# A change to a kernel

A Trainium2 kernel in Tile for eight cores. Each change is traced through the code before it is run; then its result is given, and at the end why.

## The inputs

From the reference program:

~~~python
kernel_name = 'mk_adj_preln_d2_adj_r2_2b9f6e'
~~~

The reference program's inputs, by name, type and shape, before any split over the cores:

~~~text
x: bfloat16 [3327, 256]
adj: bfloat16 [3327, 3327]
L0_gnn_W_sa: bfloat16 [256, 256]
L0_gnn_a_sa: bfloat16 [1, 512]
L0_gnn_W_gcnb: bfloat16 [256, 256]
L0_gnn_b_gcnb: bfloat16 [256]
L0_gnn_Wa: bfloat16 [1, 512]
L0_gnn_ba: bfloat16 [1]
L0_gnn_Wb: bfloat16 [1, 512]
L0_gnn_bb: bfloat16 [1]
L1_gnn_W: bfloat16 [256, 256]
L1_gnn_b: bfloat16 [256]
~~~

## The kernel

This version passes the check below.

~~~python
from concourse import mybir
import concourse.bass as bass
from concourse.masks import make_identity
BF = mybir.dt.bfloat16
F32 = mybir.dt.float32
U16 = mybir.dt.uint16
ALU = mybir.AluOpType
ACT = mybir.ActivationFunctionType
N = 3327
D = 256
R = 416
HX = 262
CH = [(0, 128), (128, 128), (256, 128), (384, 32)]
H1 = 256
W2 = R - H1
EPS = 1e-5
BIG = 32768.0
def input_shard_spec():
    return {}
def kernel(tc, ins, outs):
    with tc.sbuf_pool(name="sb", bufs=1) as sb, tc.psum_pool(name="ps", bufs=1) as ps, tc.manual_schedule():
        def group(name, w):
            return [sb.tile([128, 8, w], BF, name=f"{name}{c}", tag=f"{name}{c}") for c in range(3)] + [
                sb.tile([128, 2, w], BF, name=f"{name}3", tag=f"{name}3")]
        hg, h2g, og = group("hg", HX), group("h2g", D), group("og", D)
        with tc.collective(replica_groups=[list(range(8))], shared_outs=[t[:] for t in hg + h2g + og], sems=12) as cc:
            body(tc, ins, outs, sb, ps, cc, hg, h2g, og)
        out = outs[0]
        sp, act = tc.nc.sync, tc.nc.scalar
        for c in range(3):
            sp.dma_start(out=out[0:7 * R, :].rearrange("(r l) f -> l r f", l=R)[c * 128:(c + 1) * 128],
                         in_=og[c][:, 0:7, :])
            act.dma_start(out=out[2911 + c * 128:2911 + (c + 1) * 128, :], in_=og[c][:, 7, :])
        for r in range(8):
            o = r * R + 384 - (r == 7)
            act.dma_start(out=out[o:o + 32, :].rearrange("(t p) f -> p t f", t=2),
                          in_=og[3][r * 16:(r + 1) * 16, :, :])
def body(tc, ins, outs, sb, ps, cc, hg, h2g, og):
    nc = tc.nc
    x, adj = ins["x"], ins["adj"]
    pe, dve, act, pool, sp = nc.tensor, nc.vector, nc.scalar, nc.gpsimd, nc.sync
    def S(shape, dt, name, tag=None):
        return sb.tile(shape, dt, name=name, tag=tag or name)
    def P(shape, dt, tag, bufs=1):
        return ps.tile(shape, dt, name=f"p_{tag}", tag=tag, bufs=bufs)
    def TR(shape, dt=F32):
        return P(shape, dt, "tr", 3)
    pid = sp.partition_id()
    base = nc.s_assert_within(sp.snap(pid * R - (pid + 1) // 8), 0, N - R,
                               skip_runtime_bounds_check_because="pid is in range(8)")
    rows = S([12, 128], BF, "rows")
    act.dma_start(out=rows[0:4, :], in_=ins["L0_gnn_a_sa"][0, :].rearrange("(q p) -> q p", p=128))
    wsa = S([128, 2, D], BF, "wsa")
    act.dma_start(out=wsa[:], in_=ins["L0_gnn_W_sa"].rearrange("(k p) o -> p k o", p=128))
    act.dma_start(out=rows[4:8, :], in_=ins["L0_gnn_Wa"][0, :].rearrange("(q p) -> q p", p=128))
    act.dma_start(out=rows[8:12, :], in_=ins["L0_gnn_Wb"][0, :].rearrange("(q p) -> q p", p=128))
    dum = S([1, 1], F32, "dum")
    dve.memset(dum[:], 0.0)
    act.activation(dum[:], dum[:], ACT.Exp)
    xo = S([128, 4, D], BF, "xo")
    sp.dma_start(out=xo[:, 0:3, :], in_=x[bass.ds(base, 384), :].rearrange("(c p) f -> p c f", p=128))
    sp.dma_start(out=xo[:32, 3, :], in_=x[bass.ds(base + 384, 32), :])
    A = [S([104, 4, 832], BF, f"A{b}") for b in range(4)]
    pool.memset(A[3][:, :, R:R + 1], 0.0)
    def load_adj(b):
        segs = [(0, 832 * b, 832)] if b < 3 else [(0, 2496, 416), (417, 2912, 415)]
        for o, s, n in segs:
            sp.dma_start(out=A[b][:, :, o:o + n],
                         in_=adj[bass.ds(base, R), s:s + n].rearrange("(c p) f -> p c f", p=104))
    load_adj(0)
    load_adj(1)
    wb = S([128, 2, 258], BF, "wb")
    brow = S([1, 258], BF, "brow")
    w1 = S([128, 2, D], BF, "w1")
    b1bc = S([128, D], BF, "b1bc")
    def late_loads():
        load_adj(2)
        load_adj(3)
        sp.dma_start(out=wb[:, :, 0:D], in_=ins["L0_gnn_W_gcnb"].rearrange("(k p) o -> p k o", p=128))
        sp.dma_start(out=brow[:, 0:D], in_=ins["L0_gnn_b_gcnb"][:].rearrange("(a f) -> a f", a=1))
        sp.dma_start(out=brow[:, D:D + 1], in_=ins["L0_gnn_ba"][:].rearrange("(a f) -> a f", a=1))
        sp.dma_start(out=brow[:, D + 1:D + 2], in_=ins["L0_gnn_bb"][:].rearrange("(a f) -> a f", a=1))
        sp.dma_start(out=w1[:], in_=ins["L1_gnn_W"].rearrange("(k p) o -> p k o", p=128))
        sp.dma_start(out=b1bc[:], in_=ins["L1_gnn_b"][:].partition_broadcast(128))
    ident = S([128, 128], BF, "ident")
    make_identity(nc, ident[:])
    identf = S([128, 128], F32, "identf")
    make_identity(nc, identf[:])
    ones = S([128, 1], BF, "ones")
    pool.memset(ones[:], 1.0)
    onesf = S([128, 1], F32, "onesf")
    pool.memset(onesf[:], 1.0)
    one_row = S([1, 128], BF, "one_row")
    pool.memset(one_row[:], 1.0)
    zrow = S([1, 512], BF, "zrow")
    pool.memset(zrow[:], 0.0)
    mhalf = S([128, 4], F32, "mhalf")
    pool.memset(mhalf[:], -0.5)
    hx = S([128, 4, HX], BF, "hx")
    pool.memset(hx[:, :, D:D + 2], 1.0)
    def zero_bank(t):
        pe.matmul(t, zrow[:, 0:128], zrow[:], start=True, stop=False, skip_group_check=True)
    rt = TR([128, 12], BF)
    pe.transpose(rt[:], rows[:], ident[:12, :12])
    rc = S([128, 12], BF, "rc")
    dve.tensor_copy(rc[:], rt[:])
    wT = S([128, 2, D], BF, "wT")
    wtp = TR([128, 2, D], BF)
    for oc in range(2):
        for k in range(2):
            pe.transpose(wtp[:, oc, k * 128:(k + 1) * 128], wsa[:, k, oc * 128:(oc + 1) * 128], ident[:])
    dve.tensor_copy(wT[:], wtp[:])
    abc = S([128, 4, 128], BF, "abc")
    act.copy(abc[:], rc[:, 0:4].unsqueeze(2).to_broadcast([128, 4, 128]))
    vps = TR([128, 2, D])
    for s in range(2):
        for oc in range(2):
            pe.matmul(vps[:, s, :], abc[:, 2 * s + oc, :], wT[:, oc, :], start=(oc == 0), stop=(oc == 1))
    vbc = S([128, 2, D], F32, "vbc")
    act.copy(vbc[:], vps[:])
    xn = S([128, 4, D], F32, "xn")
    scr = S([128, D], F32, "scr")
    st = S([128, 4, 6], F32, "st")
    mv = S([128, 4, 2], F32, "mv")
    dve.memset(mv[:], 1.0)
    rstd = S([128, 4], F32, "rstd")
    nmr = S([128, 4], F32, "nmr")
    sl = S([128, 4], F32, "sl")
    dve.memset(sl[:], 0.0)
    sr = S([128, 4], F32, "sr")
    ve = S([128, 4], F32, "ve")
    def stats(cs):
        for c in cs:
            n = CH[c][1]
            dve.bn_stats(st[:n, c, :], xo[:n, c, :])
        for c in cs:
            n = CH[c][1]
            dve.bn_aggr(mv[:n, c, :], st[:n, c, :])
        lo, hi = cs[0], cs[-1] + 1
        dve.tensor_scalar(ve[:, lo:hi], mv[:, lo:hi, 1], EPS, None, op0=ALU.add)
        pool.tensor_tensor(rstd[:, lo:hi], ve[:, lo:hi], mhalf[:, lo:hi], op=ALU.pow)
    def shift(lo, hi):
        dve.scalar_tensor_tensor(nmr[:, lo:hi], mv[:, lo:hi, 0], -1.0, rstd[:, lo:hi], op0=ALU.mult, op1=ALU.mult)
    def normed(c, eng):
        n = CH[c][1]
        cs = slice(c, c + 1)
        eng.tensor_scalar(xn[:n, c, :], xo[:n, c, :], rstd[:n, cs], nmr[:n, cs], op0=ALU.mult, op1=ALU.add)
    def relu1(c):
        n = CH[c][1]
        cs = slice(c, c + 1)
        act.activation(hx[:n, c, 0:D], xo[:n, c, :], ACT.Relu, bias=nmr[:n, cs], scale=rstd[:n, cs])
    def right_score(c):
        n = CH[c][1]
        cs = slice(c, c + 1)
        dve.scalar_tensor_tensor(scr[:n, :], xn[:n, c, :], 0.0, vbc[:n, 1, :], op0=ALU.max, op1=ALU.mult,
                                 accum_out=sr[:n, cs])
    def right_score_out(c):
        n = CH[c][1]
        cs = slice(c, c + 1)
        dve.tensor_scalar(hx[:n, c, D + 2:D + 4].bitcast(F32), sr[:n, cs], -0.99, None, op0=ALU.mult)
        act.activation(hx[:n, c, D + 4:D + 6].bitcast(F32), sr[:n, cs], ACT.Exp, scale=-0.01)
    def left_score(c):
        n = CH[c][1]
        dve.scalar_tensor_tensor(scr[:n, :], xn[:n, c, :], 0.0, vbc[:n, 0, :], op0=ALU.max, op1=ALU.mult,
                                 accum_out=sl[:n, c:c + 1])
    def bcast(cc, dst, src, c, sem):
        if c < 3:
            inc = cc.remote_dma_broadcast_einops(dst[c][:].bitcast(U16), src[:, c, :].bitcast(U16), remote_sem=sem,
                                                 repeat="R p f -> S p R f")
        else:
            inc = cc.remote_dma_broadcast_einops(dst[3][:].bitcast(U16).rearrange("p t f -> p (t f)"),
                                                 src[:32, 3, :].bitcast(U16),
                                                 remote_sem=sem, repeat="R (t p) f -> S (R p) (t f)",
                                                 sizes=dict(t=2))
        cc.wait_inc(sem, inc, acquire=[dst[c][:]])
    sems = cc.sems
    wg = S([128, 2, 2], BF, "wg")
    def gate_weights():
        dve.tensor_copy(wb[:, :, D], rc[:, 4:6])
        dve.tensor_copy(wb[:, :, D + 1], rc[:, 8:10])
        dve.tensor_copy(wg[:, :, 0], rc[:, 6:8])
        dve.tensor_copy(wg[:, :, 1], rc[:, 10:12])
    prs = {}
    for b in range(4):
        for c in range(3):
            prs[(b, c)] = [(2 * b, c), (2 * b + 1, c)]
    prs[(None, 3)] = [(0, 3), (1, 3)]
    Ar = S([104, 4, 2, 8, 16], BF, "Ar")
    def gather_rem(b):
        src = A[b][:].rearrange("i c (r l) -> i c r l", l=R)
        for t in range(2):
            lo = 384 + 16 * t
            pool.tensor_copy(Ar[:, :, t, 2 * b:2 * b + 2, :], src[:, :, :, lo:lo + 16])
    adjT, mT = {}, {}
    seq = [(b, c) for b in range(4) for c in range(3)] + [(None, 3)]
    tps = {}
    def transp(p):
        key = seq[p]
        b = key[0]
        tp = TR([128, 2, 512], BF)
        for k, (r, c) in enumerate(prs[key]):
            for ci in range(4):
                if c < 3:
                    off = (r % 2) * R + c * 128
                    src = A[b][:, ci, off:off + 128]
                else:
                    src = Ar[:, ci, r, :, :].rearrange("i r l -> i (r l)")
                pe.transpose(tp[:, k, ci * 104:(ci + 1) * 104], src, ident[:104, :104])
        tps[p] = tp
    def evac(p, eng):
        at = S([128, 2, R], BF, f"adjT{p}")
        if eng is act:
            act.copy(at[:], tps[p][:, :, 0:R])
        else:
            dve.tensor_copy(at[:], tps[p][:, :, 0:R])
        adjT[seq[p]] = at
    def mask(p):
        mt = S([128, 2, R], BF, f"mT{p}")
        dve.tensor_scalar(mt[:], adjT[seq[p]][:], 0.0, -BIG, op0=ALU.is_equal, op1=ALU.mult)
        mT[seq[p]] = mt
    cu = S([128, 4], F32, "cu")
    sln = S([128, R], F32, "sln")
    def left_rows():
        slp = TR([128, R])
        for c, (o, n) in enumerate(CH):
            pe.matmul(slp[:, o:o + n], sl[:n, c:c + 1].to_broadcast([n, 128]), identf[:n, :n], start=True, stop=True)
        act.mul(sln[:], slp[:], -0.99)
        act.activation(cu[:], sl[:], ACT.Exp, scale=0.01)
    hT = S([128, 2, R], BF, "hT")
    def own_hT():
        tp = TR([128, 2, 512], BF)
        for d in range(2):
            for c, (o, n) in enumerate(CH):
                pe.transpose(tp[:, d, o:o + n], hx[:n, c, d * 128:(d + 1) * 128], ident[:n, :n])
        act.copy(hT[:], tp[:, :, 0:R])
    bank = {}
    for t in ("A1", "A2", "E2"):
        bank[t] = P([128, 512], F32, t)
        zero_bank(bank[t][:])
    after_sends = S([32, 1], F32, "after_sends")
    stats([0])
    stats([1, 2, 3])
    transp(0)
    shift(0, 1)
    normed(0, dve)
    relu1(0)
    right_score(0)
    evac(0, act)
    shift(1, 4)
    right_score_out(0)
    normed(1, pool)
    bcast(cc, hg, hx, 0, sems[0])
    relu1(1)
    left_score(0)
    right_score(1)
    normed(2, pool)
    relu1(2)
    right_score_out(1)
    transp(1)
    normed(3, pool)
    bcast(cc, hg, hx, 1, sems[1])
    left_score(1)
    right_score(2)
    relu1(3)
    right_score_out(2)
    bcast(cc, hg, hx, 2, sems[2])
    right_score(3)
    transp(2)
    right_score_out(3)
    bcast(cc, hg, hx, 3, sems[3])
    sp.dma_start(out=after_sends[:], in_=hx[0:32, 3, D + 4:D + 6].bitcast(F32))
    late_loads()
    left_score(2)
    left_score(3)
    evac(1, act)
    transp(3)
    left_rows()
    evac(2, act)
    transp(4)
    evac(3, dve)
    mask(0)
    mask(1)
    mask(2)
    own_hT()
    evac(4, act)
    gather_rem(0)
    gather_rem(1)
    transp(5)
    evac(5, dve)
    mask(3)
    hv = [S([128, 8, 258], BF, f"hv{c}") for c in range(3)] + [S([128, 2, 258], BF, "hv3")]
    A1 = bank["A1"][:].rearrange("p (d n) -> p d n", d=2)
    A2 = bank["A2"][:, 0:2 * W2].rearrange("p (d n) -> p d n", d=2)
    E1 = [P([128, 512], F32, f"E1{c}") for c in range(2)]
    E2 = bank["E2"][:, 0:2 * W2].rearrange("p (d n) -> p d n", d=2)
    T2 = bank["E2"][:, 2 * W2:3 * W2]
    e1, e2 = {}, {}
    ws = {}
    def scores(s, lo, n):
        key = seq[s]
        w = sb.tile([128, 2, n], F32, name="w", tag=f"w{lo}", bufs=2)
        for k, (r, c) in enumerate(prs[key]):
            dve.scalar_tensor_tensor(w[:, k, :], sln[:, lo:lo + n], hg[c][:, r, D + 2:D + 4].bitcast(F32),
                                     mT[key][:, k, lo:lo + n], op0=ALU.add, op1=ALU.min)
        ws[(s, lo)] = w
    def weights(s, lo, n, store):
        e = sb.tile([128, 2, n], BF, name="e", tag=f"e{lo}", bufs=5 if lo == 0 else 9)
        act.activation(e[:], ws[(s, lo)][:], ACT.Exp)
        store[s] = e
    def values(s):
        for r, c in prs[seq[s]]:
            pool.tensor_scalar(hv[c][:, r, :], hg[c][:, r, 0:258], hg[c][:, r, D + 4:D + 6].bitcast(F32), 1.0,
                               op0=ALU.mult, op1=ALU.mult)
    def agg_a(s, dst, lo, n):
        key = seq[s]
        for k, (r, c) in enumerate(prs[key]):
            for d in range(2):
                pe.matmul(dst[:, d, :], hg[c][:, r, d * 128:(d + 1) * 128], adjT[key][:, k, lo:lo + n],
                          start=False, stop=False, skip_group_check=True)
    def agg_e1(s):
        for k, (r, c) in enumerate(prs[seq[s]]):
            for i in range(2):
                pe.matmul(E1[i][:, 0:258], e1[s][:, k, i * 128:(i + 1) * 128], hv[c][:, r, :],
                          start=(s == 0 and k == 0), stop=(s == 12 and k == 1))
    def agg_e2(s):
        for k, (r, c) in enumerate(prs[seq[s]]):
            for d in range(2):
                pe.matmul(E2[:, d, :], hv[c][:, r, d * 128:(d + 1) * 128], e2[s][:, k, :],
                          start=False, stop=False, skip_group_check=True)
    def sum_e2(ss):
        g = 0
        for s in ss:
            for k, (r, c) in enumerate(prs[seq[s]]):
                pe.matmul(T2[32 * g:32 * g + 1, :], hv[c][:, r, D:D + 1], e2[s][:, k, :],
                          start=False, stop=False, skip_group_check=True, tile_position=(0, 32 * g))
                g += 1
    AT = S([128, 2, R], BF, "AT")
    x05 = S([128, 4, D], F32, "x05")
    t1 = S([128, 4, D], F32, "t1")
    g = S([128, 4, 2], F32, "g")
    ET = S([128, 2, R], BF, "ET")
    x1 = S([128, 4, D], F32, "x1")
    y = S([128, 4, D], F32, "y")
    h2 = S([128, 4, D], BF, "h2")
    st2 = S([128, 4, 6], F32, "st2")
    mv2 = S([128, 4, 2], F32, "mv2")
    ve2 = S([128, 4], F32, "ve2")
    rs2 = S([128, 4], F32, "rs2")
    nm2 = S([128, 4], F32, "nm2")
    ca = S([128, 4], F32, "ca")
    gate_weights()
    def gcn_branch(c):
        o, n = CH[c]
        xb = TR([128, 258])
        for d in range(2):
            pe.matmul(xb[:n, :], AT[:, d, o:o + n], wb[:, d, :], start=(d == 0), stop=False, skip_group_check=True)
        pe.matmul(xb[:n, :], one_row[:, :n], brow[:], start=False, stop=False, skip_group_check=True)
        for d in range(2):
            pe.matmul(xb[:n, D:D + 2], hT[:, d, o:o + n], wg[:, d, :], start=False, stop=(d == 1),
                      skip_group_check=True)
        act.activation(g[:n, c, :], xb[:n, D:D + 2], ACT.Tanh, scale=0.5)
        dve.tensor_scalar(g[:n, c, :], g[:n, c, :], 0.5, 0.5, op0=ALU.mult, op1=ALU.add)
        dve.tensor_scalar(t1[:n, c, :], xb[:n, 0:D], g[:n, c, 1:2], None, op0=ALU.mult)
    def gate(c, total):
        n = CH[c][1]
        cs = slice(c, c + 1)
        dve.scalar_tensor_tensor(ca[:n, cs], cu[:n, cs], EPS, total, op0=ALU.mult, op1=ALU.add)
        dve.reciprocal(ca[:n, cs], ca[:n, cs])
        dve.tensor_tensor(ca[:n, cs], g[:n, c, 0:1], ca[:n, cs], op=ALU.mult)
    def attn_branch(c):
        o, n = CH[c]
        cs = slice(c, c + 1)
        xa = TR([128, D])
        for d in range(2):
            pe.matmul(xa[:n, :], ET[:, d, o:o + n], wsa[:, d, :], start=(d == 0), stop=(d == 1))
        dve.scalar_tensor_tensor(y[:n, c, :], xa[:n, :], ca[:n, cs], t1[:n, c, :], op0=ALU.mult, op1=ALU.add)
        act.activation(y[:n, c, :], y[:n, c, :], ACT.Tanh, scale=0.5)
    def norm2(c):
        n = CH[c][1]
        cs = slice(c, c + 1)
        dve.scalar_tensor_tensor(x1[:n, c, :], y[:n, c, :], 0.5, x05[:n, c, :], op0=ALU.mult, op1=ALU.add)
        dve.bn_stats(st2[:n, c, :], x1[:n, c, :])
        dve.bn_aggr(mv2[:n, c, :], st2[:n, c, :])
        dve.tensor_scalar(ve2[:n, cs], mv2[:n, c, 1:2], EPS, None, op0=ALU.add)
        pool.tensor_tensor(rs2[:n, cs], ve2[:n, cs], mhalf[:n, 0:1], op=ALU.pow)
    def norm2_apply(c):
        n = CH[c][1]
        cs = slice(c, c + 1)
        dve.scalar_tensor_tensor(nm2[:n, cs], mv2[:n, c, 0:1], -1.0, rs2[:n, cs], op0=ALU.mult, op1=ALU.mult)
        act.activation(h2[:n, c, :], x1[:n, c, :], ACT.Relu, bias=nm2[:n, cs], scale=rs2[:n, cs])
        bcast(cc, h2g, h2, c, sems[4 + c])
    LAG = 3
    n2, m2 = 0, 0
    def half2_scores():
        nonlocal n2
        if n2 < 13:
            scores(n2, H1, W2)
            n2 += 1
    def half2_weights():
        nonlocal m2
        if m2 < n2:
            weights(m2, H1, W2, e2)
            m2 += 1
    for s in range(13 + LAG):
        p = s + 6
        if p == 10:
            gather_rem(2)
        if p == 12:
            gather_rem(3)
        if s < 13:
            scores(s, 0, H1)
            values(s)
        if p < 13:
            transp(p)
        if s < 13:
            agg_a(s, A1, 0, H1)
        if s >= 1 and s < 14:
            weights(s - 1, 0, H1, e1)
        if p < 13:
            evac(p, dve if p % 2 else act)
        if p - 2 < 13:
            mask(p - 2)
        if s >= 4:
            half2_weights()
            if n2 < 9:
                half2_scores()
        if s == 12:
            act.copy(AT[:, :, 0:H1], A1)
        if s >= LAG:
            agg_e1(s - LAG)
    pool.tensor_scalar(x05[:, 0:2, :], xo[:, 0:2, :], 0.5, 1.0, op0=ALU.add, op1=ALU.mult)
    esb = S([128, 2, D], BF, "esb")
    act.copy(esb[:, 0, :], E1[0][:, 0:D])
    dve.tensor_copy(esb[:, 1, :], E1[1][:, 0:D])
    gcn_branch(0)
    gcn_branch(1)
    for c in range(2):
        gate(c, E1[c][:, D:D + 1])
    def a2e2(s):
        half2_weights()
        half2_scores()
        if s < 13:
            agg_a(s, A2, H1, W2)
        if s >= LAG:
            agg_e2(s - LAG)
            if (s - LAG) % 2 == 1:
                sum_e2([s - LAG - 1, s - LAG])
            elif s - LAG == 12:
                sum_e2([12])
    for s in range(2):
        a2e2(s)
    for c in range(2):
        tp = TR([128, 2, 128], BF)
        for d in range(2):
            pe.transpose(tp[:, d, :], esb[:, c, d * 128:(d + 1) * 128], ident[:])
        if c == 0:
            act.copy(ET[:, :, 0:128], tp[:])
        else:
            dve.tensor_copy(ET[:, :, 128:256], tp[:])
    for s in range(2, 5):
        a2e2(s)
    attn_branch(0)
    attn_branch(1)
    norm2(0)
    norm2(1)
    for s in range(5, 10):
        a2e2(s)
    norm2_apply(0)
    norm2_apply(1)
    pool.tensor_scalar(x05[:, 2:3, :], xo[:, 2:3, :], 0.5, 1.0, op0=ALU.add, op1=ALU.mult)
    pool.tensor_scalar(x05[:32, 3:4, :], xo[:32, 3:4, :], 0.5, 1.0, op0=ALU.add, op1=ALU.mult)
    for s in range(10, 13):
        a2e2(s)
    act.copy(AT[:, :, H1:R], A2)
    for s in range(13, 13 + LAG):
        a2e2(s)
    t2s = S([128, W2], F32, "t2s")
    act.copy(ET[:, :, H1:R], E2)
    dve.tensor_copy(t2s[:], T2)
    gcn_branch(2)
    gcn_branch(3)
    for c in (2, 3):
        o, n = CH[c]
        tcol = TR([128, 1])
        pe.matmul(tcol[:n, :], t2s[:, o - H1:o - H1 + n], onesf[:], start=True, stop=True)
        gate(c, tcol[:n, :])
    attn_branch(2)
    attn_branch(3)
    dp = TR([128, 512])
    zero_bank(dp[:])
    for q in range(0, 13, 2):
        gi = 0
        for s in seq[q:q + 2]:
            for k in range(2):
                pe.matmul(dp[32 * gi:32 * gi + 1, 0:R], ones[:], mT[s][:, k, :], start=False, stop=False,
                          skip_group_check=True, tile_position=(0, 32 * gi))
                gi += 1
    norm2(2)
    norm2(3)
    norm2_apply(2)
    norm2_apply(3)
    degr = S([128, R], F32, "degr")
    act.mul(degr[:], dp[:, 0:R], 1.0 / BIG)
    deg = S([128, 4], F32, "deg")
    dinv = S([128, 4], F32, "dinv")
    deg1 = S([128, 4], F32, "deg1")
    dg = S([128, 4, 128], BF, "dg")
    dcol = TR([128, 4])
    for c, (o, n) in enumerate(CH):
        pe.matmul(dcol[:n, c:c + 1], degr[:, o:o + n], onesf[:], start=True, stop=True)
    for c, (o, n) in enumerate(CH):
        cs = slice(c, c + 1)
        dve.tensor_scalar(deg[:n, cs], dcol[:n, cs], 26.0 * 128.0, 1.0, op0=ALU.add, op1=ALU.max)
        dve.reciprocal(dinv[:n, cs], deg[:n, cs])
        dve.tensor_scalar(deg1[:n, cs], deg[:n, cs], 1.0, None, op0=ALU.add)
        pool.tensor_scalar(dg[:n, c, :n], ident[:n, :n], deg1[:n, cs], 1.0, op0=ALU.mult, op1=ALU.mult)
    CT = S([128, 2, R], BF, "CT")
    ob = S([128, 4, D], BF, "ob")
    z = S([128, 4, D], F32, "z", "xn")
    HALF = [(0, H1), (H1, R)]
    C = [[P([128, 512], F32, t) for t in tt] for tt in (("A1", "E10"), ("E11", "A2"))]
    seq2 = [(b, c) for c in range(3) for b in range(4)] + [(None, 3)]
    def agg2(hf, s, k, start=False, stop=False):
        lo, hi = HALF[hf]
        r, c = prs[seq2[s]][k]
        for d in range(2):
            pe.matmul(C[hf][d][:, 0:hi - lo], h2g[c][:, r, d * 128:(d + 1) * 128], adjT[seq2[s]][:, k, lo:hi],
                      start=start, stop=stop, skip_group_check=True)
    def own2(hf):
        lo, hi = HALF[hf]
        for c in (2 * hf, 2 * hf + 1):
            o, n = CH[c]
            for d in range(2):
                pe.matmul(C[hf][d][:, o - lo:o - lo + n], h2[:n, c, d * 128:(d + 1) * 128], dg[:n, c, :n],
                          start=False, stop=False, skip_group_check=True)
    for s in range(8):
        for k in range(2):
            for hf in range(2):
                agg2(hf, s, k, start=(s == 0 and k == 0))
    own2(0)
    own2(1)
    for hf, (lo, hi) in enumerate(HALF):
        for s in range(8, 13):
            for k in range(2):
                agg2(hf, s, k, stop=(s == 12))
        act.copy(CT[:, 0, lo:hi], C[hf][0][:, 0:hi - lo])
        dve.tensor_copy(CT[:, 1, lo:hi], C[hf][1][:, 0:hi - lo])
        if hf == 0:
            continue
        for c in range(4):
            o, n = CH[c]
            zp = TR([128, D])
            for d in range(2):
                pe.matmul(zp[:n, :], CT[:, d, o:o + n], w1[:, d, :], start=(d == 0), stop=(d == 1))
            dve.scalar_tensor_tensor(z[:n, c, :], zp[:n, :], dinv[:n, c:c + 1], b1bc[:n, :],
                                     op0=ALU.mult, op1=ALU.add)
            dve.scalar_tensor_tensor(ob[:n, c, :], z[:n, c, :], 0.0, x1[:n, c, :], op0=ALU.max, op1=ALU.add)
            bcast(cc, og, ob, c, sems[8 + c])
~~~

## The check

Each version is built for the chip and then run in the instruction-level simulator with its race detector on. The run must end, and the outputs must be finite and agree with the reference within bounds. A version can fail by a data race, a semaphore race, a deadlock, NaN or inf, wrong values, a read of memory that it has not written, or a refusal by the build. The simulator fills memory that was never written with NaN and refuses most reads of bytes that still belong to an earlier tile. Tile gives a tile its slot at its first write; tiles of one tag take their slots in the order in which the code first writes them, while other ready work may be reordered; a deadlock over slots is found when the kernel is built. The race detector takes semaphore waits and drains, with what follows from them, as order. Queue order serves between TensorE's matmuls and transposes, except in the row-tile case below; on another engine it does not order a compute instruction's write after an earlier compute instruction's read, whatever the distance. It also counts as data races, when nothing orders them, two engines on one PSUM bank and 32-partition quadrant, reads included; two matmuls from different row tiles of one tiling mode into one bank and quadrant; and two Pool instructions in which different Q7 cores both read or both write the same 16 partitions, the cores being counted from each operand's start partition. A wait on an engine's compute instruction covers its earlier compute instructions. Most reads of SBUF or PSUM bytes last written under another tensor's name are refused, padding included.

## Change 1, to the kernel above

~~~diff
--- before.py
+++ after.py
@@ -69,12 +69,12 @@
                          in_=adj[bass.ds(base, R), s:s + n].rearrange("(c p) f -> p c f", p=104))
     load_adj(0)
     load_adj(1)
+    load_adj(2)
     wb = S([128, 2, 258], BF, "wb")
     brow = S([1, 258], BF, "brow")
     w1 = S([128, 2, D], BF, "w1")
     b1bc = S([128, D], BF, "b1bc")
     def late_loads():
-        load_adj(2)
         load_adj(3)
         sp.dma_start(out=wb[:, :, 0:D], in_=ins["L0_gnn_W_gcnb"].rearrange("(k p) o -> p k o", p=128))
         sp.dma_start(out=brow[:, 0:D], in_=ins["L0_gnn_b_gcnb"][:].rearrange("(a f) -> a f", a=1))
@@ -130,9 +130,13 @@
     sr = S([128, 4], F32, "sr")
     ve = S([128, 4], F32, "ve")
     def stats(cs):
+        bstats(cs)
+        astats(cs)
+    def bstats(cs):
         for c in cs:
             n = CH[c][1]
             dve.bn_stats(st[:n, c, :], xo[:n, c, :])
+    def astats(cs):
         for c in cs:
             n = CH[c][1]
             dve.bn_aggr(mv[:n, c, :], st[:n, c, :])
@@ -192,7 +196,7 @@
             lo = 384 + 16 * t
             pool.tensor_copy(Ar[:, :, t, 2 * b:2 * b + 2, :], src[:, :, :, lo:lo + 16])
     adjT, mT = {}, {}
-    seq = [(b, c) for b in range(4) for c in range(3)] + [(None, 3)]
+    seq = [(b, c) for c in range(3) for b in range(3)] + [(3, c) for c in range(3)] + [(None, 3)]
     tps = {}
     def transp(p):
         key = seq[p]
@@ -221,14 +225,14 @@
     cu = S([128, 4], F32, "cu")
     sln = S([128, R], F32, "sln")
     def left_rows():
-        slp = TR([128, R])
+        slp = P([128, 512], F32, "E10")
         for c, (o, n) in enumerate(CH):
             pe.matmul(slp[:, o:o + n], sl[:n, c:c + 1].to_broadcast([n, 128]), identf[:n, :n], start=True, stop=True)
-        act.mul(sln[:], slp[:], -0.99)
+        act.mul(sln[:], slp[:, 0:R], -0.99)
         act.activation(cu[:], sl[:], ACT.Exp, scale=0.01)
     hT = S([128, 2, R], BF, "hT")
     def own_hT():
-        tp = TR([128, 2, 512], BF)
+        tp = P([128, 2, 512], BF, "E11")
         for d in range(2):
             for c, (o, n) in enumerate(CH):
                 pe.transpose(tp[:, d, o:o + n], hx[:n, c, d * 128:(d + 1) * 128], ident[:n, :n])
@@ -239,55 +243,63 @@
         zero_bank(bank[t][:])
     after_sends = S([32, 1], F32, "after_sends")
     stats([0])
-    stats([1, 2, 3])
-    transp(0)
+    bstats([1, 2])
     shift(0, 1)
     normed(0, dve)
     relu1(0)
     right_score(0)
-    evac(0, act)
+    right_score_out(0)
+    bstats([3])
+    astats([1, 2, 3])
+    transp(0)
+    transp(3)
+    bcast(cc, hg, hx, 0, sems[0])
     shift(1, 4)
-    right_score_out(0)
     normed(1, pool)
-    bcast(cc, hg, hx, 0, sems[0])
     relu1(1)
     left_score(0)
     right_score(1)
+    right_score_out(1)
     normed(2, pool)
     relu1(2)
-    right_score_out(1)
-    transp(1)
-    normed(3, pool)
     bcast(cc, hg, hx, 1, sems[1])
     left_score(1)
     right_score(2)
+    right_score_out(2)
+    normed(3, pool)
     relu1(3)
-    right_score_out(2)
     bcast(cc, hg, hx, 2, sems[2])
     right_score(3)
-    transp(2)
     right_score_out(3)
     bcast(cc, hg, hx, 3, sems[3])
     sp.dma_start(out=after_sends[:], in_=hx[0:32, 3, D + 4:D + 6].bitcast(F32))
     late_loads()
+    evac(0, act)
+    transp(6)
     left_score(2)
     left_score(3)
+    evac(3, act)
+    transp(1)
+    left_rows()
+    evac(6, dve)
+    mask(0)
     evac(1, act)
-    transp(3)
-    left_rows()
-    evac(2, act)
     transp(4)
-    evac(3, dve)
-    mask(0)
-    mask(1)
-    mask(2)
-    own_hT()
-    evac(4, act)
     gather_rem(0)
     gather_rem(1)
+    own_hT()
+    transp(7)
+    evac(4, dve)
+    mask(1)
+    evac(7, act)
+    transp(2)
+    evac(2, dve)
+    mask(2)
     transp(5)
-    evac(5, dve)
-    mask(3)
+    evac(5, act)
+    transp(8)
+    evac(8, act)
+    gather_rem(2)
     hv = [S([128, 8, 258], BF, f"hv{c}") for c in range(3)] + [S([128, 2, 258], BF, "hv3")]
     A1 = bank["A1"][:].rearrange("p (d n) -> p d n", d=2)
     A2 = bank["A2"][:, 0:2 * W2].rearrange("p (d n) -> p d n", d=2)
@@ -344,6 +356,7 @@
     h2 = S([128, 4, D], BF, "h2")
     st2 = S([128, 4, 6], F32, "st2")
     mv2 = S([128, 4, 2], F32, "mv2")
+    pool.memset(mv2[:], 1.0)
     ve2 = S([128, 4], F32, "ve2")
     rs2 = S([128, 4], F32, "rs2")
     nm2 = S([128, 4], F32, "nm2")
@@ -375,21 +388,25 @@
             pe.matmul(xa[:n, :], ET[:, d, o:o + n], wsa[:, d, :], start=(d == 0), stop=(d == 1))
         dve.scalar_tensor_tensor(y[:n, c, :], xa[:n, :], ca[:n, cs], t1[:n, c, :], op0=ALU.mult, op1=ALU.add)
         act.activation(y[:n, c, :], y[:n, c, :], ACT.Tanh, scale=0.5)
-    def norm2(c):
-        n = CH[c][1]
-        cs = slice(c, c + 1)
-        dve.scalar_tensor_tensor(x1[:n, c, :], y[:n, c, :], 0.5, x05[:n, c, :], op0=ALU.mult, op1=ALU.add)
-        dve.bn_stats(st2[:n, c, :], x1[:n, c, :])
-        dve.bn_aggr(mv2[:n, c, :], st2[:n, c, :])
-        dve.tensor_scalar(ve2[:n, cs], mv2[:n, c, 1:2], EPS, None, op0=ALU.add)
-        pool.tensor_tensor(rs2[:n, cs], ve2[:n, cs], mhalf[:n, 0:1], op=ALU.pow)
-    def norm2_apply(c):
-        n = CH[c][1]
-        cs = slice(c, c + 1)
-        dve.scalar_tensor_tensor(nm2[:n, cs], mv2[:n, c, 0:1], -1.0, rs2[:n, cs], op0=ALU.mult, op1=ALU.mult)
-        act.activation(h2[:n, c, :], x1[:n, c, :], ACT.Relu, bias=nm2[:n, cs], scale=rs2[:n, cs])
-        bcast(cc, h2g, h2, c, sems[4 + c])
-    LAG = 3
+    def norm2(lo, hi):
+        for c in range(lo, hi):
+            n = CH[c][1]
+            dve.scalar_tensor_tensor(x1[:n, c, :], y[:n, c, :], 0.5, x05[:n, c, :], op0=ALU.mult, op1=ALU.add)
+            dve.bn_stats(st2[:n, c, :], x1[:n, c, :])
+        for c in range(lo, hi):
+            n = CH[c][1]
+            dve.bn_aggr(mv2[:n, c, :], st2[:n, c, :])
+        dve.tensor_scalar(ve2[:, lo:hi], mv2[:, lo:hi, 1], EPS, None, op0=ALU.add)
+        pool.tensor_tensor(rs2[:, lo:hi], ve2[:, lo:hi], mhalf[:, lo:hi], op=ALU.pow)
+    def norm2_apply(lo, hi):
+        dve.scalar_tensor_tensor(nm2[:, lo:hi], mv2[:, lo:hi, 0], -1.0, rs2[:, lo:hi], op0=ALU.mult, op1=ALU.mult)
+        for c in range(lo, hi):
+            n = CH[c][1]
+            cs = slice(c, c + 1)
+            act.activation(h2[:n, c, :], x1[:n, c, :], ACT.Relu, bias=nm2[:n, cs], scale=rs2[:n, cs])
+            bcast(cc, h2g, h2, c, sems[4 + c])
+    LAG = 2
+    W2_EARLY = 6
     n2, m2 = 0, 0
     def half2_scores():
         nonlocal n2
@@ -401,54 +418,49 @@
         if m2 < n2:
             weights(m2, H1, W2, e2)
             m2 += 1
-    for s in range(13 + LAG):
-        p = s + 6
-        if p == 10:
-            gather_rem(2)
-        if p == 12:
+    late_t = {4: 9, 5: 10, 6: 11, 8: 12}
+    for s in range(13):
+        scores(s, 0, H1)
+        if s + 3 < 13 and s + 3 < 9 or s >= 7 and s + 2 < 13:
+            mask(s + 3 if s + 3 < 9 else s + 2)
+        if s == 7:
             gather_rem(3)
-        if s < 13:
-            scores(s, 0, H1)
-            values(s)
-        if p < 13:
-            transp(p)
-        if s < 13:
-            agg_a(s, A1, 0, H1)
-        if s >= 1 and s < 14:
+        values(s)
+        if s in late_t:
+            transp(late_t[s])
+        agg_a(s, A1, 0, H1)
+        if s >= 1:
             weights(s - 1, 0, H1, e1)
-        if p < 13:
-            evac(p, dve if p % 2 else act)
-        if p - 2 < 13:
-            mask(p - 2)
-        if s >= 4:
+        if s in late_t:
+            evac(late_t[s], act if s < 8 else dve)
+        if s >= 7:
             half2_weights()
-            if n2 < 9:
+            if n2 < W2_EARLY:
                 half2_scores()
-        if s == 12:
-            act.copy(AT[:, :, 0:H1], A1)
         if s >= LAG:
             agg_e1(s - LAG)
+    weights(12, 0, H1, e1)
+    act.copy(AT[:, :, 0:H1], A1)
+    agg_a(0, A2, H1, W2)
+    agg_a(1, A2, H1, W2)
+    agg_e1(11)
+    agg_a(2, A2, H1, W2)
+    gcn_branch(0)
+    gcn_branch(1)
+    agg_e1(12)
     pool.tensor_scalar(x05[:, 0:2, :], xo[:, 0:2, :], 0.5, 1.0, op0=ALU.add, op1=ALU.mult)
+    def sum_next(s):
+        if s % 2 == 1:
+            sum_e2([s - 1, s])
+        elif s == 12:
+            sum_e2([12])
     esb = S([128, 2, D], BF, "esb")
     act.copy(esb[:, 0, :], E1[0][:, 0:D])
     dve.tensor_copy(esb[:, 1, :], E1[1][:, 0:D])
-    gcn_branch(0)
-    gcn_branch(1)
     for c in range(2):
         gate(c, E1[c][:, D:D + 1])
-    def a2e2(s):
-        half2_weights()
-        half2_scores()
-        if s < 13:
-            agg_a(s, A2, H1, W2)
-        if s >= LAG:
-            agg_e2(s - LAG)
-            if (s - LAG) % 2 == 1:
-                sum_e2([s - LAG - 1, s - LAG])
-            elif s - LAG == 12:
-                sum_e2([12])
-    for s in range(2):
-        a2e2(s)
+    agg_a(3, A2, H1, W2)
+    agg_a(4, A2, H1, W2)
     for c in range(2):
         tp = TR([128, 2, 128], BF)
         for d in range(2):
@@ -457,28 +469,40 @@
             act.copy(ET[:, :, 0:128], tp[:])
         else:
             dve.tensor_copy(ET[:, :, 128:256], tp[:])
-    for s in range(2, 5):
-        a2e2(s)
+    agg_a(5, A2, H1, W2)
+    agg_a(6, A2, H1, W2)
+    half2_scores()
     attn_branch(0)
     attn_branch(1)
-    norm2(0)
-    norm2(1)
-    for s in range(5, 10):
-        a2e2(s)
-    norm2_apply(0)
-    norm2_apply(1)
+    half2_weights()
+    for s in range(0, 3):
+        agg_e2(s)
+        sum_next(s)
+    half2_scores()
+    norm2(0, 2)
+    half2_weights()
+    half2_scores()
+    half2_scores()
+    for s in range(3, 7):
+        agg_e2(s)
+        sum_next(s)
+    norm2_apply(0, 2)
+    for s in range(7, 13):
+        agg_a(s, A2, H1, W2)
+    act.copy(AT[:, :, H1:R], A2)
     pool.tensor_scalar(x05[:, 2:3, :], xo[:, 2:3, :], 0.5, 1.0, op0=ALU.add, op1=ALU.mult)
     pool.tensor_scalar(x05[:32, 3:4, :], xo[:32, 3:4, :], 0.5, 1.0, op0=ALU.add, op1=ALU.mult)
-    for s in range(10, 13):
-        a2e2(s)
-    act.copy(AT[:, :, H1:R], A2)
-    for s in range(13, 13 + LAG):
-        a2e2(s)
+    for s in range(7, 13):
+        half2_weights()
+        half2_scores()
+        agg_e2(s)
+        sum_next(s)
+        if s == 10:
+            gcn_branch(2)
+            gcn_branch(3)
     t2s = S([128, W2], F32, "t2s")
     act.copy(ET[:, :, H1:R], E2)
     dve.tensor_copy(t2s[:], T2)
-    gcn_branch(2)
-    gcn_branch(3)
     for c in (2, 3):
         o, n = CH[c]
         tcol = TR([128, 1])
@@ -495,10 +519,8 @@
                 pe.matmul(dp[32 * gi:32 * gi + 1, 0:R], ones[:], mT[s][:, k, :], start=False, stop=False,
                           skip_group_check=True, tile_position=(0, 32 * gi))
                 gi += 1
-    norm2(2)
-    norm2(3)
-    norm2_apply(2)
-    norm2_apply(3)
+    norm2(2, 4)
+    norm2_apply(2, 4)
     degr = S([128, R], F32, "degr")
     act.mul(degr[:], dp[:, 0:R], 1.0 / BIG)
     deg = S([128, 4], F32, "deg")
~~~

### Trace

1. The diff, hunk by hunk.
   - `load_adj(2)` moves ahead of `late_loads`; buffer `A[2]`, sp queue.
   - `stats` splits into `bstats` and `astats`; `st`, `mv`, `ve`, `rstd`.
   - `seq` is reordered: 0..8 run over c then b in 0..2, 9..11 are (3, c), 12 is (None, 3).
   - `left_rows` takes PSUM tag E10 and `own_hT` takes E11, in place of "tr".
   - The opening order of stats, transposes, evacuations, masks, broadcasts and gathers changes; tags "tr", adjT, mT, and `Ar`.
   - `mv2` gets a memset; `norm2` and `norm2_apply` take ranges.
   - LAG becomes 2 and `W2_EARLY = 6` is new.
   - The first-half loop is rewritten with `late_t`; tags w0, e0, w256, e256.
   - The second half is unrolled by hand: `agg_a` on A2, `agg_e2`, `sum_next`, and separate `half2_scores`/`half2_weights` calls.
   - The tail calls `norm2(2, 4)` and `norm2_apply(2, 4)`.

2. `load_adj(2)` writes the same region of `A[2]` as before, only earlier. It has no earlier reader, and it fills all 832 columns. This closes.

3. Statistics: is `mv[:, 1:4, 1]` whole when `ve` reads it? `dve.memset(mv[:], 1.0)` covers partitions 32..127 of chunk 3. `astats([1, 2, 3])` gives lo=1, hi=4, and `bstats` has filled `st` for 1, 2 and 3 by then. `shift(0, 1)` needs only column 0, from `stats([0])`. `right_score_out(0)` follows `right_score(0)` and precedes `bcast(cc, hg, hx, 0, sems[0])`. Each later broadcast likewise follows its `relu1` and `right_score_out`. Nothing is sent stale.

4. Does the new `seq` match the A buffers? p0, p3, p6 are b=0; p1, p4, p7 are b=1; p2, p5, p8 are b=2. Each transpose therefore reads the A block named by its key. `prs` is keyed by (b, c), so pairs travel with keys. `seq2` is separate and looks up `adjT` by key. The degree loop sums over all keys in any order. Consistent.

5. Tag "tr", three slots. First writes run rt, wtp, vps, t0, t3, t6, t1, t4, t7, t2, t5, t8. t6 takes the slot of vps, already copied; t1 takes the slot of t0 (`evac(0, act)` stands earlier); t4 that of t3; t7 that of t6 (`evac(6, dve)` earlier); t2 that of t1; t5 that of t4; t8 that of t7. Then t9 follows evac(2), t10 evac(5), t11 evac(8), and t12 `evac(9)` at s=4. Every slot is freed by a line printed before its new first write, so there is no cycle.

6. E10 and E11: three "tr" banks plus A1, A2, E2, E10, E11 are eight, as many as the Trainium skill's PSUM page gives per partition. `slp` is [128, 512] fp32, 2 KiB; the bf16 [128, 2, 512] tile is also 2 KiB. `slp[:, 0:R]` is written on all 128 partitions because the stationary operand is broadcast to 128 columns. E1's first matmul uses `start=(s == 0 and k == 0)`, and only columns 0..256 are read later. Both old tiles are read before E1's first write at s=2.

7. Masks: mask 0..2 stand before the loop; s=0 makes mask 3, s=5 makes mask 8, s=6 makes none, s=7 makes 9, s=10 makes 12. `scores(9)` runs at s=9, after its mask at s=7. `evac` of p=9 is at s=4 and of p=12 at s=8, ahead of masks at s=7 and s=10. `gather_rem(3)` at s=7 precedes `transp(12)` at s=8. Closed.

8. First-half w0 has bufs 2. `scores(s)` wants the slot of w(s-2), read by `weights(s-2)` in trip s-1. e0 has 5 slots and a lag of 2. `agg_e1(10)` is at s=12, and 11 and 12 come after, the last with `stop`. This holds.

9. `mv2` memset to 1.0 fills the inactive partitions of chunk 3, so `ve2[:, 2:4]`, `rs2` and `nm2` are finite and written. `mhalf[:, lo:hi]` is a written [128, 4] tile. `x05` for 0..1 and 2..3 is written before its `norm2`.

10. Tag w256, bufs=2: count n2 (scores issued) and m2 (weights issued). At s=7, `half2_weights` does nothing (0 < 0 is false) and scores gives n2=1. s=8: m2=1, n2=2. s=10: m2=3, n2=4. s=12: m2=5, n2=6, and `n2 < W2_EARLY` stops there.

11. After the loop: `half2_scores()` before `attn_branch(0)` gives n2=7, with w5 and w6 unread, both slots in use. `half2_weights()` gives m2=6. The next `half2_scores()` gives n2=8, unread w6 and w7. After `norm2(0, 2)`, `half2_weights()` gives m2=7, unread w7. Then two calls, `half2_scores()` and `half2_scores()`: the first gives n2=9, unread w7 and w8; the second wants a slot for w9 while w7 and w8 both wait for their reader.

12. Can w7 be read without passing score 9? Its reader is `weights(7)`, an ACT Exp issued by the `half2_weights()` in `for s in range(7, 13)`. Before it on ACT stand the Relu activations of `norm2_apply(0, 2)`. These read `nm2`, written by `dve.scalar_tensor_tensor(nm2[:, lo:hi], ...)`, which stands on DVE after score 9. The chain is: score 9 (DVE) waits for the w7 slot; the slot waits for weights 7 (ACT); that sits behind Relu, which waits for nm2; nm2 sits behind score 9. The skill's PSUM page states that the ScalarE and VectorE queues are strict FIFO, so in written order this is a closed cycle.

13. Could reordering break it? `weights(7)` needs only w7 and an e256 slot, and e256 has nine. If the scheduler moved it ahead of the Relu, the cycle would open. The body runs under `tc.manual_schedule()`, which by its name keeps the written order, and the code before the change never has more unread tiles of a tag than slots: its `a2e2` issues weights before scores, leaving one pending.

14. Remaining places: `sum_next` covers pairs 0-1, 2-3, up to 10-11, then 12. `agg_e2(3..6)` use e2 up to 6, and m2=7 covers them. Later trips also hold three unread w tiles while n2 < 13, repeating the fault. AT and A2 order is sound: `agg_a` 0..6 and then 7..12 precede the copy.

15. Data flow, PSUM tags and masks hold. The one fault is the third outstanding w256 tile with two slots. It concerns slots, so the build should meet it before any value is computed. The forecast is a deadlock, with some doubt left only for a reordering of `weights(7)`.

Verdict before the run: it deadlocks (chance of passing: 14 in 100).

### Result

The version deadlocked.

~~~text
concourse.bass_interp.DeadlockException: Deadlock detected!
Tile w_817 (needed by I-818, InstTensorScalarPtr from kernel.py::315) is waiting for a slot of tag 'w256' of pool 'sb' (bufs=2); all of that tag's slots are held by w_801, w_814.
If the tiles on a line above must be live at the same time, raise bufs= for their tag or give some of them another tag.
Core 0, ins I-819, InstTensorScalarPtr from kernel.py::315 deadlocked waiting for instruction I-818, InstTensorScalarPtr from kernel.py::315 to start in instruction I-819
Core 0, ins I-844, InstTensorScalarPtr from kernel.py::402 deadlocked waiting for instruction I-819, InstTensorScalarPtr from kernel.py::315 to start in instruction I-844
Core 0, ins I-845, InstActivation from kernel.py::406 deadlocked waiting for instruction I-844, InstTensorScalarPtr from kernel.py::402 to complete in instruction I-845
Core 0, ins I-846, InstRemoteDMABroadcastHostgenTriggerAnt from kernel.py::172 deadlocked waiting for instruction I-845, InstActivation from kernel.py::406 to complete in instruction I-846
Core 0, ins I-847, InstRemoteWaitInc from kernel.py::179 deadlocked waiting for instruction I-846, InstRemoteDMABroadcastHostgenTriggerAnt from kernel.py::172 to complete in instruction I-847
Core 0, ins I-848, InstActivation from kernel.py::406 deadlocked waiting for instruction I-844, InstTensorScalarPtr from kernel.py::402 to complete in instruction I-848
Core 0, ins I-848, InstActivation from kernel.py::406 deadlocked waiting for instruction I-845, InstActivation from kernel.py::406 to start in instruction I-848
Core 0, ins I-849, InstRemoteDMABroadcastHostgenTriggerAnt from kernel.py::172 deadlocked waiting for instruction I-848, InstActivation from kernel.py::406 to complete in instruction I-849
Core 0, ins I-849, InstRemoteDMABroadcastHostgenTriggerAnt from kernel.py::172 deadlocked waiting for instruction I-847, InstRemoteWaitInc from kernel.py::179 to start in instruction I-849
~~~

## Trying a fix

Step 11 finds it: w_817 is w9, needed by I-818; w_801 and w_814 are w7 and w8. I-844 is step 12's `nm2`. A repair must read w7 before score 9; a `half2_weights()` between the paired scores does so and cures step 14's repetitions too.

~~~diff
--- before.py
+++ after.py
@@ -483,4 +483,5 @@
     half2_weights()
     half2_scores()
+    half2_weights()
     half2_scores()
     for s in range(3, 7):
~~~

After the pair m2=8 and n2=10, so w8 and w9 fill two slots. Each later trip reads one before writing one; m2 reaches 13 at s=11, ahead of `agg_e2(12)`. Weights 9 takes the first reused e256 slot at s=8, after `agg_e2(0)` and its sum. No memory is added. The remaining risk is a race or value fault that the build's deadlock hid; the other tags were recounted without one. Chance of passing: 88 in 100.

The patched version passed the check.

The run confirms that the added `half2_weights()` cures the fault; the patched version was not run on a chip. It keeps the change, giving up only the adjacency of two scores. "must read w7 before score 9" is too strong: a third `w256` slot would also serve; not run. "step 14's repetitions" close no cycle. "Each later trip reads one before writing one" holds for s=7 to 9; trips 10 and 11 only read, 12 does neither.

## Why change 1 failed

The deciding rule is `bufs=2` plus the written order that `tc.manual_schedule()` keeps on each engine: under it, a score that lacks a slot holds everything behind it on VectorE. In the original kernel `a2e2` protected the tag, calling `half2_weights()` before `half2_scores()`, so at most one score was pending when the next was issued.

On a chip. The build stops while the instructions are being ordered, so no program exists and nothing reaches a chip.

The trace in hindsight. The forecast of a deadlock was right, and steps 10 to 12 decided it; their totals hold when recounted.

Step 14 is false in "repeating the fault". With 10 scores and 7 weights, each trip s=7 to 9 does leave three unread tiles, but the awaited weights come first on ScalarE in the next trip. Only weights 8, 9 and 10 are needed there, none behind work that waits for the blocked score, so no cycle closes; not run. The patched version keeps two unread tiles there.

Step 13 rested partly on the name `tc.manual_schedule()`; its doubt about reordering is settled by the deadlock. Its claim that the earlier code never has more unread tiles of a tag than slots holds for `w256` but is false for `e256`: there, at `a2e2(1)`, weights 9 makes ten unread tiles against nine slots and waits for `agg_e2(0)` and `sum_e2([0, 1])`, printed later, which TensorE reaches without waiting for it, so no cycle closes.

To carry over. When a loop that pairs each producer with its consumer is unrolled by hand, count the unread tiles against `bufs` after every call. At each excess, check whether the awaited reader, or anything queued ahead of it, depends on the blocked producer or on work queued behind that producer; if neither does, the producer only waits.
